# A change to a kernel

A Trainium2 kernel in raw Bass. Each change is traced through the code before it is run; then its result is given, and at the end why.

## The inputs

From the reference program:

~~~python
kernel_name = 'mk_early_fusion_d1_tok_img1024_r4_3ef7e2'
~~~

The reference program's inputs, by name, type and shape:

~~~text
x: float32 [4, 1, 512, 256]
txt: float32 [4, 32, 256]
L0_tok_w_qkv: float32 [768, 256]
L0_tok_b_qkv: float32 [768]
L0_tok_w_out: float32 [256, 256]
L0_tok_b_out: float32 [256]
L0_attn_W1: float32 [256, 768]
L0_attn_b1: float32 [768]
L0_attn_W2: float32 [256, 256]
L0_attn_b2: float32 [256]
L0_ffn_router_weight: float32 [32, 256]
L0_ffn_e_score_correction_bias: float32 [32]
L0_ffn_gate_up_proj: float32 [32, 256, 256]
L0_ffn_down_proj: float32 [32, 256, 128]
L0_ffn_shared_gate: float32 [512, 256]
L0_ffn_shared_up: float32 [512, 256]
L0_ffn_shared_down: float32 [256, 512]
~~~

## The kernel

This version passes the check below. Parts that the changes do not touch are left out, as marked.

~~~python
from contextlib import ExitStack
import concourse.bass as bass
from concourse import mybir
ALU = mybir.AluOpType
ACT = mybir.ActivationFunctionType
AX = mybir.AxisListType
F32 = mybir.dt.float32
BF16 = mybir.dt.bfloat16
I32 = mybir.dt.int32
U32 = mybir.dt.uint32
P = 128
NB, S_IMG, S_TXT, D = 4, 512, 32, 256
# ... lines 13 to 15 left out
HEADS, HD = 16, 16
GROUPS, GH = 4, 4
KC = D // P
PARTS = 3
STACK = 6 * HD
# ... lines 21 to 25 left out
class Turns:
    def __init__(self, banks, segments):
        self.place, self.per = {}, {}
        before = [0] * banks
        for segment, names in segments:
            count = [0] * banks
            for i, name in enumerate(names):
# ... lines 33 to 43 left out
def attention_layer(nc, tag, causal, xT, w_qk, b_qk, w_v, b_v, w_o, b_o, consts, qk_dram, residual, txt, y_dram,
                    ynT_dram, yn_dram=None, router=None, odds_dram=None, following=None, projected=False):
    S = S_ALL if causal else S_IMG
    TAIL = S - S_IMG
    KT = S_IMG // P
    VT = KT + (1 if causal else 0)
    R = STACK + 2
    G = GROUPS
    ORDER = (0, 2, 1, 3)
    if causal:
        max_units = [(0, (0, 1, 2, 3)), (1, (0, 1)), (1, (2, 3))] + \
            [(i, (h,)) for i in (2, 3) for h in range(GH)] + [("tail", 0), ("tail", 1)]
    else:
        max_units = [(i, (h,)) for i in range(KT) for h in range(GH)]
    if causal:
        score_units = [(0, (h,)) for h in range(GH)] + [(1, (h,)) for h in range(GH)] + \
            [(2, (0, 1)), (2, (2, 3)), (3, (0, 1, 2, 3)), ("tail", 0), ("tail", 1)]
# ... lines 61 to 66 stand in the diff
    def score_steps(g):
        out, at = [], 0
        for j in range(KT):
            ahead = min(SU, units_of[j][-1] + 3)
            out += [("s", g, u) for u in range(at, ahead)] + [("av", g, j)]
            at = max(at, ahead)
        out += [("s", g, u) for u in range(at, SU)]
        return out + ([("ot", g)] if TAIL else [])
    def output_steps():
        c = [("ct", i) for i in range(len(v_pairs))]
        p = [("cp", i) for i in range(len(v_pairs))]
        return [c[0], c[1], p[0]] + ([c[2], p[1], p[2]] if len(c) > 2 else [p[1]])
    def norm_steps():
        return [x for i in range(len(v_pairs)) for x in (("nm", i), ("nx", i))] + \
            ([("lg",)] if router is not None else []) + [("store_norm",)]
    def project_steps(tail=TAIL):
        return ([("qt",)] if tail else []) + [("qk", m) for m in range(4)]
    def projected_width(segment):
        return S_ALL if segment == "last" else S
    def turned(db, g):
        return [("on", db, g)] + ([("nt", db, g)] if TAIL else [])
    def body_steps(first, last):
        out = []
# ... lines 90 to 104 stand in the diff
                    put(0.6, 1.0, project_steps())
                elif following:
                    put(0.6, 1.0, project_steps(S_TXT))
            else:
                if k < 3 or not last:
                    put(0.05, 0.15, [("tr", (k + 1) // G, (k + 1) % G)])
                put(0.15, 0.3, turned(0, k - 1))
                if k == 1 and not first:
                    put(0.1, 0.8, norm_steps())
                if not last:
                    put(0.3 if k == 1 else 0.0, 0.4 if k == 1 else 0.01, [("load", 1, k - 1)])
                    if k == 1:
# ... lines 117 to 126 stand in the diff
                 norm_steps())]
    MISC_KINDS = ("tr", "ot", "on", "nt", "qt", "qk", "v", "ct", "cp", "nx", "lg", "text")
    misc = Turns(2, [(n, [x for x in xs if x[0] in MISC_KINDS]) for n, xs in segments])
    scores = Turns(3, [(n, [x for x in xs if x[0] == "s"]) for n, xs in segments])
    ctx = ExitStack()
    with ctx:
        def sb(name, shape, dt):
            return ctx.enter_context(nc.sbuf_tensor(f"{tag}_{name}", shape, dt))
        def ps(name, shape, dt):
            return ctx.enter_context(nc.psum_tensor(f"{tag}_{name}", shape, dt))
        def sem(name):
            return ctx.enter_context(nc.semaphore(f"{tag}_{name}"))
        wqk = sb("wqk", [P, KC, 2 * D], F32)
        bqk = sb("bqk", [P, 4], F32)
# ... lines 141 to 144 left out
        ident_bf = sb("ident_bf", [P, P], BF16)
        ident_f = sb("ident_f", [P, P], F32)
        mask_q = sb("mask_q", [P, P], BF16)
        mask_k = sb("mask_k", [P, P], BF16)
        mask_qt = sb("mask_qt", [P, S_TXT], BF16)
# ... lines 150 to 152 left out
        q_stack = sb("q_stack", [P, G, GH, S], BF16)
        k_stack = sb("k_stack", [P, G, GH, S], BF16)
# ... lines 155 to 157 left out
        v_ones = sb("v_ones", [P, VT, G, GH, 32], F32)
# ... lines 159 to 167 left out
        o_inv = sb("o_inv", [P, G, VT, GH], F32)
# ... lines 169 to 172 left out
        y_rows = sb("y_rows", [P, VT, D], F32)
        stats = sb("stats", [P, VT, 6], F32)
        mean_var = sb("mean_var", [P, VT, 2], F32)
        eps = sb("eps", [P, 2], F32)
        minus_half = sb("minus_half", [P, 2], F32)
        shifted = sb("shifted", [P, VT], F32)
        rstd = sb("rstd", [P, VT], F32)
        yn = sb("yn", [P, VT, D], F32)
        ynT = sb("ynT", [P, KC, VT * P], F32)
        w_router = sb("router", [P, KC, E], F32)
        odds = sb("odds", [P, VT, E], F32)
        mx = [ps(f"mx{i}", [P, 512], F32) for i in range(2)]
        sc = [ps(f"sc{i}", [P, 512], F32) for i in range(3)]
# ... lines 186 to 191 stand in the diff
        s_xv = sem("x_for_v_loaded")
        s_stack = [sem(f"stack{g}_loaded") for g in range(G)]
        s_mrow = [sem(f"max_rows{g}_loaded") for g in range(G)]
        s_qk_stored = [sem(f"qk_of_groups{2 * i}{2 * i + 1}_stored") for i in range(2)]
        s_mx_ready = sem("max_scores_ready")
        s_mx_free = sem("max_banks_free")
        s_sc_ready = [sem(f"scores{i}_ready") for i in range(3)]
        s_exp = [sem(f"scores{i}_exp_done") for i in range(3)]
        s_av_done = sem("probs_used")
        s_o_read = sem("o_read")
        s_ms_ready = [sem(f"misc{i}_ready") for i in range(2)]
        s_ms_read = [sem(f"misc{i}_read") for i in range(2)]
        s_negt = sem("neg_max_tail_done")
# ... lines 205 to 207 left out
        s_rest = sem("qk_rest_ready")
        s_mid = sem("qk_mid_ready")
        s_low = sem("qk_low_ready")
        s_inv = sem("o_inverse_ready")
        s_res = sem("residual_loaded")
        s_base = sem("base_ready")
        s_out = sem("rows_stored")
        s_stats = sem("stats_done")
        s_dve = sem("vector_waited")
        s_sp = sem("sync_waited")
        s_set = sem("norm_constants_set")
        s_mv = sem("mean_var_done")
        s_shift = sem("variance_shifted")
        s_rstd = sem("inverse_deviation_ready")
        s_yn = sem("normalized_rows_ready")
        s_yn_out = sem("normalized_rows_stored")
        s_txt = sem("text_loaded")
# ... lines 225 to 231 stand in the diff
        def run(eng, handle):
            for segment, steps in segments:
                if segment == "middle":
                    with eng.Fori(1, NB - 1) as b:
                        for x in steps:
                            handle(segment, b, x)
                else:
                    b = {"prologue": -1, "first": 0, "last": NB - 1, "epilogue": NB}[segment]
                    for x in steps:
                        handle(segment, b, x)
        def width(j):
# ... lines 243 to 250 stand in the diff
                if x[0] == "text":
                    bank, n = misc.of(segment, b, x)
                    sp.wait_ge(s_ms_read[bank], n + 1)
                    y_b = y_dram.rearrange("(b s) d -> b s d", b=NB)
                    sp.dma_start(y_b[:, S_IMG:S_ALL, :], txt).then_inc(s_txt_out, 16)
                    for c in range(KC):
                        sp.dma_start(ynT_rows[:, c, :].rearrange("p (b s) -> p b s", b=NB)[:, :, S_IMG:S_ALL],
                                     ynT[:, c, 0:P].rearrange("p (b s) -> p b s", b=NB)).then_inc(s_txt_out, 16)
                elif x[0] == "store_norm":
                    bank, n = misc.of(segment, b, ("nx", NP_ - 1) if router is None else ("lg",))
                    sp.wait_ge(s_ms_read[bank], n + 1)
                    sp.sem_inc(s_sp, 1)
                    sp.dma_start(ynT_rows[:, :, bass.ds(b * S_ALL - S_ALL, S)], ynT[:, :, 0:S]).then_inc(s_yn_out, 16)
                    if yn_dram is not None:
# ... lines 265 to 267 left out
                        sp.dma_start(yn_b[S_IMG:S, 0:D], yn[0:TAIL, KT, :]).then_inc(s_yn_out, 16)
# ... lines 269 to 271 left out
                        sp.dma_start(odds_b[S_IMG:S, :], odds[0:TAIL, KT, :]).then_inc(s_yn_out, 16)
                elif x[0] == "load_x":
                    if segment != "prologue":
                        sp.wait_ge(s_high, b * 4 + 4)
                    if segment == "last":
                        sp.dma_start(wqk[:], following[0]).then_inc(s_first, 16)
                        sp.dma_start(bqk[:], following[1]).then_inc(s_first, 16)
                        sp.wait_ge(s_yn_out, 2 * YN)
                        sp.wait_ge(s_txt_out, 16 * (1 + KC))
                        sp.dma_start(xb[:], ynT_rows[:, :, 0:S_ALL]).then_inc(s_xb, 16)
                    else:
                        sp.dma_start(xb[:, :, 0:S], x_dram[:, :, bass.ds(b * S + S, S)]).then_inc(s_xb, 16)
                elif x[0] == "load_xv":
                    if segment != "prologue":
                        bank, n = misc.of(segment, b, ("v", NP_ - 1))
# ... lines 287 to 296 stand in the diff
                elif x[0] == "load_res":
                    sp.wait_ge(s_base, b)
                    rows = residual[bass.ds(b * S_ALL - S_ALL, S_ALL), :]
                    sp.dma_start(res[:, 0:KT, :], rows[0:S_IMG, :].rearrange("(t p) d -> p t d", p=P)
                                 ).then_inc(s_res, 16)
                    sp.dma_start(res[0:TAIL, KT, :], rows[S_IMG:S, :]).then_inc(s_res, 16)
                elif x[0] == "qk":
                    m = ORDER[x[1]]
                    sp.wait_ge(s_low, b * 4 + (x[1] + 5))
                    if segment == "last":
                        dst = following[2][m // 2, 0:1, m % 2]
                    else:
                        dst = qk_dram[m // 2, bass.ds(b + 1, 1), m % 2]
                    sp.dma_start(dst.rearrange("b c p t -> p (b c) t"), qk_part[:, m, :, 0:projected_width(segment)]
                                 ).then_inc(s_qk_stored[m % 2], 16)
                elif x[0] == "load":
                    _, db, g = x
                    if segment != "prologue":
                        sp.wait_ge(s_av_done, b * (G * KT) + (KT + (g + 1) * KT * db))
# ... lines 316 to 320 left out
                    for at, n in ((0, 3), (3, 2), (5, 1)):
                        r = slice(HD * at, HD * (at + n))
                        sp.dma_start(q_stack[r, g].rearrange("p h t -> p (h t)"), q[0:n]
                                     ).then_inc(s_stack[g], 16)
                        sp.dma_start(k_stack[r, g].rearrange("p h t -> p (h t)"),
                                     k[3 - n:4 - n].to_broadcast([n, HD, GH * S])).then_inc(s_stack[g], 16)
                elif x[0] == "tr":
# ... lines 328 to 330 left out
                    for part in range(2):
                        sp.dma_start(q_stack[STACK + part:STACK + part + 1, g, :, 0:S_IMG],
                                     max_rows[GH * part:GH * part + GH, g % 2, :]).then_inc(s_mrow[g], 16)
                        if TAIL:
                            sp.dma_start(q_stack[STACK + part:STACK + part + 1, g, :, S_IMG:S],
                                         max_rows_t[part:part + 1, g % 2, :].rearrange("p (h q) -> p h q", h=GH)
                                         ).then_inc(s_mrow[g], 16)
                elif x[0] == "cp":
# ... lines 339 to 344 left out
                        sp.dma_start(y_b[P * lo:P * full, :].rearrange("(t p) d -> p t d", p=P),
                                     y_rows[:, lo:full, :]).then_inc(s_out, 16)
                    else:
                        sp.dma_start(y_b[S_IMG:S, :], y_rows[0:TAIL, KT, :]).then_inc(s_out, 16)
            if txt is not None:
                sp.dma_start(y_rows[:, 0, :], txt.rearrange("b s d -> (b s) d")).then_inc(s_txt, 16)
            run(sp, handle)
            sp.wait_ge(s_out, 16 + 16 * NP_ * NB)
            sp.wait_ge(s_yn_out, YN * (NB + 1))
            if following:
                for stored in s_qk_stored:
                    sp.wait_ge(stored, 32 * (NB + 1))
            if txt is not None:
                sp.wait_ge(s_txt_out, 16 * (1 + KC))
        @block.tensor
        def _(pe):
            pe.wait_ge(s_first, 32)
            def handle(segment, b, x):
                kind = x[0]
                if kind in MISC_KINDS:
                    bank, n = misc.of(segment, b, x)
                    pe.wait_ge(s_ms_read[bank], n)
                    m_, done = ms[bank], s_ms_ready[bank]
                    m_bf = m_[:, :].bitcast(BF16)
                if kind == "mx":
# ... lines 370 to 376 stand in the diff
                    out = mx[(g * MU + u) % 2]
                    if i == "tail":
                        lo, w = (0, S_IMG) if hs == 0 else (S_IMG, TAIL)
                        for h in range(GH):
                            r = slice(32 * h, 32 * h + 32)
                            mm = pe.matmul(out[r, 0:w], q_stack[0:STACK, g, h, S_IMG:S],
                                           k_stack[0:STACK, g, h, lo:lo + w], start=True, stop=(hs == 0))
                            if hs == 1:
                                mm = pe.matmul(out[r, 0:w], ident_bf[:, 0:32], mask_qt[:, :], start=False, stop=True)
                    else:
                        w = P * (i + 1) if causal else S_IMG
                        for n_, h in enumerate(hs):
                            mm = pe.matmul(out[:, n_ * w:n_ * w + w], q_stack[0:STACK, g, h, P * i:P * i + P],
                                           k_stack[0:STACK, g, h, 0:w], start=True, stop=not causal)
                            if causal:
                                mm = pe.matmul(out[:, n_ * w + w - P:n_ * w + w], ident_bf[:, :], mask_q[:, :],
                                               start=False, stop=True)
                    mm.then_inc(s_mx_ready, 1)
                elif kind == "tr":
                    _, db, g = x
                    pe.wait_ge(s_mpart, b * G + (db * G + g + 1))
                    for i in range(KT):
                        mm = pe.transpose(m_bf[0:2 * GH, P * i:P * i + P],
                                          max_part[:, g % 2, i, :, :].rearrange("p a h -> p (a h)"), ident_bf[:, :])
                    if TAIL:
                        mm = pe.transpose(m_bf[0:2, 512:640], max_part_t[:, g % 2, :], ident_bf[:, :])
                    mm.then_inc(done, 1)
                elif kind == "s":
# ... lines 405 to 410 stand in the diff
                    bank, n = scores.of(segment, b, x)
                    pe.wait_ge(s_exp[bank], n)
                    out = sc[bank]
                    if (j, hs) == ("tail", 0):
                        for jj in range(KT):
                            for h in range(GH):
                                o = P * jj + 32 * h
                                mm = pe.matmul(out[:, o:o + 32], k_stack[0:R, g, h, P * jj:P * jj + P],
                                               q_stack[0:R, g, h, S_IMG:S], start=True, stop=True)
                    elif j == "tail":
                        for h in range(GH):
                            o = 32 * h
                            pe.matmul(out[0:32, o:o + 32], k_stack[0:R, g, h, S_IMG:S],
                                      q_stack[0:R, g, h, S_IMG:S], start=True, stop=False)
                            mm = pe.matmul(out[0:32, o:o + 32], ident_bf[:, 0:32], mask_k[:, 0:32],
                                           start=False, stop=True)
                    else:
                        w = width(j)
                        for n_, h in enumerate(hs):
                            o = n_ * w
                            mm = pe.matmul(out[:, o:o + w], k_stack[0:R, g, h, P * j:P * j + P],
                                           q_stack[0:R, g, h, S_IMG - w:S_IMG], start=True, stop=not causal)
                            if causal:
                                mm = pe.matmul(out[:, o:o + P], ident_bf[:, :], mask_k[:, :], start=False, stop=True)
                    mm.then_inc(s_sc_ready[bank], 1)
                elif kind == "av":
# ... lines 437 to 440 left out
                    if j == 0:
                        pe.wait_ge(s_o_read, b * G + (g + 1))
# ... lines 443 to 447 left out
                    for u in units_of[j]:
                        for n_, h in enumerate(score_units[u][1]):
# ... lines 450 to 453 left out
                elif kind == "ot":
# ... lines 455 to 458 left out
                    for jj in range(KT + 1):
                        for h in range(GH):
                            w = P if jj < KT else TAIL
                            mm = pe.matmul(m_[32 * h:32 * h + 32, 0:32], v_ones[0:w, jj, g, h, :],
                                           probs_t[0:w, P * jj + 32 * h:P * jj + 32 * h + 32], start=(jj == 0),
                                           stop=(jj == KT), skip_group_check=True)
                    mm.then_inc(done, 1)
                elif kind == "on":
                    _, db, g = x
                    pe.wait_ge(s_o_read, b * G + (db * G + g + 2))
                    for t in range(KT):
                        mm = pe.transpose(m_[:, P * t:P * t + P], o_raw[:, g % 2, P * t:P * t + P], ident_f[:, :])
                    mm.then_inc(done, 1)
                elif kind == "nt":
                    g = x[2]
                    pe.transpose(m_[0:TAIL, 0:P], o_raw[:, g % 2, S_IMG:S], ident_f[:, :]).then_inc(done, 1)
                elif kind in ("qt", "qk"):
                    if kind == "qt" or x[1] == 0:
                        if segment == "last":
                            pe.wait_ge(s_first, 64)
                        pe.wait_ge(s_xb, b * 16 + 32)
                    for m in (range(4) if kind == "qt" else (ORDER[x[1]],)):
                        lo, w = (S_IMG, S_TXT) if kind == "qt" else (0, S_IMG)
                        o = S_TXT * m if kind == "qt" else 0
                        for c in range(KC):
                            mm = pe.matmul(m_[:, o:o + w], wqk[:, c, P * m:P * m + P], xb[:, c, lo:lo + w],
                                           start=(c == 0), stop=(c == KC - 1))
                    mm.then_inc(done, 1)
                elif kind == "v":
                    lo, hi = v_pairs[x[1]]
                    if lo == 0:
                        pe.wait_ge(s_xv, b * 16 + 16)
                    for t in range(lo, hi):
                        w = P if t < KT else TAIL
                        o = D * (t - lo)
                        for c in range(KC):
# ... lines 495 to 497 left out
                elif kind == "ct":
                    lo, hi = v_pairs[x[1]]
                    if lo == 0:
                        for y in turned(-1, 3):
                            bank2, n2 = misc.of(segment, b, y)
                            pe.wait_ge(s_ms_read[bank2], n2 + 1)
                    for t in range(lo, hi):
                        for c in range(KC):
                            o = D * (t - lo) + P * c
                            mm = pe.transpose(m_[:, o:o + P], o_rows[:, t, P * c:P * c + P], ident_f[:, :])
                    mm.then_inc(done, 1)
                elif kind == "lg":
                    bank2, n2 = misc.of(segment, b, ("nx", NP_ - 1))
                    pe.wait_ge(s_ms_read[bank2], n2 + 1)
                    for t in range(VT):
                        w = P if t < KT else TAIL
                        for c in range(KC):
                            mm = pe.matmul(m_[0:w, E * t:E * t + E], ynT[:, c, P * t:P * t + w], w_router[:, c, :],
                                           start=(c == 0), stop=(c == KC - 1))
                    mm.then_inc(done, 1)
# ... lines 518 to 523 stand in the diff
                        pe.wait_ge(s_yn, (b - 1) * VT + (hi + YN0))
                    for t in range(lo, hi):
                        for c in range(KC):
                            o = D * (t - lo) + P * c
                            mm = pe.transpose(m_[:, o:o + P], yn[:, t, P * c:P * c + P], ident_f[:, :])
                    mm.then_inc(done, 1)
                elif kind == "cp":
                    lo, hi = v_pairs[x[1]]
                    bank2, n2 = misc.of(segment, b, ("ct", x[1]))
                    pe.wait_ge(s_ms_read[bank2], n2 + 1)
                    for t in range(lo, hi):
                        w = P if t < KT else TAIL
                        o = D * (t - lo)
                        for c in range(KC):
                            mm = pe.matmul(m_[0:w, o:o + D], oT[:, t, c, 0:w], wo[:, c, :], start=(c == 0),
                                           stop=(c == KC - 1))
                    mm.then_inc(done, 1)
            run(pe, handle)
        @block.scalar
        def _(act):
            act.wait_ge(s_first, 32)
            def handle(segment, b, x):
                kind = x[0]
                if kind in MISC_KINDS:
                    bank, n = misc.of(segment, b, x)
                    m_, read = ms[bank], s_ms_read[bank]
                if kind == "qt":
                    if segment != "prologue":
                        for stored in s_qk_stored:
                            act.wait_ge(stored, b * 32 + 32)
                    act.wait_ge(s_ms_ready[bank], n)
                    if segment == "last":
                        act.wait_ge(s_first, 64)
                    for m in range(4):
                        i = nc.scalar.activation(qk_full[:, m, S_IMG:S_ALL], m_[:, S_TXT * m:S_TXT * m + S_TXT],
                                                 ACT.Identity, bias=bqk[:, m:m + 1])
                    i.then_inc(read, 1)
                elif kind == "qk":
                    step = x[1]
                    m = ORDER[step]
                    if segment != "prologue":
                        for stored in s_qk_stored:
                            act.wait_ge(stored, b * 32 + 32)
                    act.wait_ge(s_ms_ready[bank], n)
                    nc.scalar.activation(qk_full[:, m, 0:S_IMG], m_[:, :], ACT.Identity,
                                         bias=bqk[:, m:m + 1]).then_inc(read, 1)
                    act.wait_ge(read, n + 1)
                    wd = projected_width(segment)
                    nc.scalar.activation(qk_part[:, m, 0, 0:wd], qk_full[:, m, 0:wd], ACT.Copy).then_inc(s_high, 1)
                    for ss in ((step - 1,) if step < 3 else (2, 3)):
                        if ss >= 0:
                            act.wait_ge(s_rest, b * 4 + (ss + 5))
                            nc.scalar.activation(qk_part[:, ORDER[ss], 1, 0:wd], qk_rest[:, ORDER[ss], 0:wd],
                                                 ACT.Copy).then_inc(s_mid, 1)
                elif kind == "tr":
                    _, db, g = x
                    act.wait_ge(s_ms_ready[bank], n)
                    act.wait_ge(s_mrow[(g + 2) % G], b * MROW + (16 + MROW * (db + (1 if g >= 2 else 0))))
                    if TAIL:
                        nc.scalar.copy(max_rows_t[:, g % 2, :], m_[:, :].bitcast(BF16)[0:2, 512:640])
                    nc.scalar.copy(max_rows[:, g % 2, :], m_[:, :].bitcast(BF16)[0:2 * GH, 0:512]).then_inc(read, 1)
                elif kind == "s":
# ... lines 586 to 595 left out
                    else:
                        act.wait_ge(s_av_done, b * (G * KT) + (g * KT + j + 1))
# ... lines 598 to 600 left out
                elif kind == "av" and x[2] == KT - 1:
                    g = x[1]
                    act.wait_ge(s_av_done, b * (G * KT) + ((g + 1) * KT + KT))
                    nc.scalar.copy(o_raw[:, g % 2, 0:S_IMG], ob[:, :]).then_inc(s_o_read, 1)
                elif kind == "ot":
                    g = x[1]
                    act.wait_ge(s_ms_ready[bank], n)
                    nc.scalar.copy(o_raw[:, g % 2, S_IMG:S], m_[:, 0:TAIL]).then_inc(read, 1)
                elif kind == "lg":
# ... lines 610 to 612 left out
                    nc.scalar.activation(odds[0:TAIL, KT, :], m_[0:TAIL, E * KT:E * VT], ACT.Exp, scale=-1.0
                                         ).then_inc(read, 1)
                elif kind in ("nx", "text"):
                    lo, hi = v_pairs[x[1]] if kind == "nx" else (0, 1)
                    act.wait_ge(s_ms_ready[bank], n)
                    if kind == "nx":
                        act.wait_ge(s_yn_out, (b - 1) * YN + YN)
                        if txt is not None:
                            act.wait_ge(s_txt_out, 16 * (1 + KC))
                    nc.scalar.copy(ynT[:, :, P * lo:P * hi].rearrange("p c (t q) -> p t c q", q=P),
                                   m_[:, 0:D * (hi - lo)].rearrange("p (t c q) -> p t c q", c=KC, q=P)
                                   ).then_inc(read, 1)
                elif kind == "ct":
                    lo, hi = v_pairs[x[1]]
                    act.wait_ge(s_ms_ready[bank], n)
                    w = P if hi <= KT else TAIL
                    nc.scalar.copy(oT[:, lo:hi, :, 0:w], m_[:, 0:D * (hi - lo)].rearrange(
                        "p (t c q) -> p t c q", c=KC, q=P)[:, :, :, 0:w]).then_inc(read, 1)
# ... lines 631 to 636 stand in the diff
            pool.sem_inc(s_yn_out, YN)
            for q in (*s_exp, s_o_read, *s_ms_read, s_base):
                pool.sem_inc(q, 1)
            pool.sem_inc(s_mx_free, 2)
            if projected:
                for q in (s_high, s_rest, s_mid, s_low):
                    pool.sem_inc(q, 4)
                pool.sem_inc(s_xb, 16)
                for q in s_qk_stored:
                    pool.sem_inc(q, 32)
            pool.sem_inc(s_av_done, KT)
            for q in (*s_mrow, s_out):
                pool.sem_inc(q, 16)
            pool.wait_ge(s_const, CONSTS)
            pool.wait_ge(s_set, 2)
            def handle(segment, b, x):
                if x[0] in ("cp", "text"):
                    lo, hi = v_pairs[x[1]] if x[0] == "cp" else (0, 1)
                    if x[0] == "cp":
                        pool.wait_ge(s_mv, (b - 1) * VT + (hi + YN0))
                    else:
                        pool.wait_ge(s_mv, 1)
                    nc.gpsimd.tensor_tensor(shifted[:, lo:hi], mean_var[:, lo:hi, 1], eps[:, 0:hi - lo], ALU.add
                                            ).then_inc(s_shift, 1)
                    if x[0] == "cp":
                        pool.wait_ge(s_shift, (b - 1) * NP_ + (x[1] + 1 + YN0))
                    else:
                        pool.wait_ge(s_shift, 1)
                    nc.gpsimd.tensor_tensor(rstd[:, lo:hi], shifted[:, lo:hi], minus_half[:, 0:hi - lo], ALU.pow
                                            ).then_inc(s_rstd, 1)
                elif x[0] == "qk":
                    step = x[1]
# ... lines 669 to 673 left out
                    for ss in ((step - 1,) if step < 3 else (2, 3)):
                        if ss >= 0:
                            mm = ORDER[ss]
                            pool.wait_ge(s_mid, b * 4 + (ss + 5))
                            nc.gpsimd.tensor_tensor(qk_part[:, mm, 2, 0:wd], qk_rest[:, mm, 0:wd],
                                                    qk_part[:, mm, 1, 0:wd],
                                                    ALU.subtract).then_inc(s_low, 1)
                elif x[0] == "load_res":
                    pool.wait_ge(s_out, (b - 1) * (16 * NP_) + 16)
                    pool.wait_ge(s_res, b * 32)
                    nc.gpsimd.tensor_tensor(base[:, 0:KT, :], res[:, 0:KT, :],
                                            bo[:, None, :].to_broadcast([P, KT, D]), ALU.add)
                    nc.gpsimd.tensor_tensor(base[0:TAIL, KT, :], res[0:TAIL, KT, :], bo[0:TAIL, :],
                                            ALU.add).then_inc(s_base, 1)
# ... lines 688 to 694 stand in the diff
            dve.wait_ge(s_const, CONSTS)
            dve.wait_ge(s_preset, 3 + (1 if TAIL else 0))
            def statistics(lo, hi, before):
                for t in range(lo, hi):
                    nc.vector.bn_stats(stats[:, t, :], y_rows[:, t, :]).then_inc(s_stats, 1)
                dve.wait_ge(s_stats, before + (hi - lo))
                dve.sem_inc(s_dve, 1)
                for t in range(lo, hi):
                    nc.vector.bn_aggr(mean_var[:, t, :], stats[:, t, :]).then_inc(s_mv, 1)
            def normalize(lo, hi):
                for t in range(lo, hi):
                    nc.vector.tensor_scalar(yn[:, t, :], y_rows[:, t, :], mean_var[:, t, 0:1], rstd[:, t:t + 1],
                                            ALU.subtract, ALU.mult).then_inc(s_yn, 1)
            def handle(segment, b, x):
                kind = x[0]
                if kind in MISC_KINDS:
                    bank, n = misc.of(segment, b, x)
                    m_, read = ms[bank], s_ms_read[bank]
                if kind == "mx":
                    _, db, g, u = x
                    i, hs = max_units[u]
                    dve.wait_ge(s_mx_ready, b * (G * MU) + ((db * G + g) * MU + u + 1))
                    src = mx[(g * MU + u) % 2]
                    if i == "tail":
                        w = S_IMG if hs == 0 else TAIL
                        nc.vector.tensor_reduce(neg_max_t[:, g % 2, hs:hs + 1], src[:, 0:w], AX.X, ALU.max,
                                                negate=True).then_inc(s_mx_free, 1)
                    else:
                        w = P * (i + 1) if causal else S_IMG
                        nc.vector.tensor_reduce(
                            neg_max[:, g % 2, i, hs[0]:hs[0] + len(hs)],
                            src[:, 0:w * len(hs)].rearrange("p (h k) -> p h k", h=len(hs)), AX.X, ALU.max,
                            negate=True).then_inc(s_mx_free, 1)
                    if u == MU - 1:
                        dve.wait_ge(s_mx_free, b * (G * MU) + (2 + (db * G + g + 1) * MU))
                        nc.vector.tensor_copy(max_part[:, g % 2, :, 0, :], neg_max[:, g % 2]).then_inc(s_mhigh, 1)
                        k = 2 if TAIL else 1
                        if TAIL:
                            nc.vector.tensor_tensor(neg_max_t[:, g % 2, 2:3], neg_max_t[:, g % 2, 0:1],
                                                    neg_max_t[:, g % 2, 1:2], ALU.min).then_inc(s_negt, 1)
                            dve.wait_ge(s_negt, b * G + (db * G + g + 1))
                            nc.vector.tensor_copy(max_part_t[:, g % 2, 0:1], neg_max_t[:, g % 2, 2:3]
                                                  ).then_inc(s_mhigh, 1)
                        dve.wait_ge(s_mhigh, b * (G * k) + (db * G + g + 1) * k)
                        if TAIL:
# ... lines 740 to 743 left out
                elif kind in ("on", "nt"):
                    _, db, g = x
                    k = 2 if TAIL else 1
                    count = (db * G + g) * k + (1 if kind == "on" else 2)
                    r, lo, hi = (slice(0, P), 0, KT) if kind == "on" else (slice(0, TAIL), KT, VT)
# ... lines 749 to 751 left out
                    dve.wait_ge(s_inv, b * (G * k) + count)
# ... lines 753 to 755 left out
                elif kind == "v":
                    lo, hi = v_pairs[x[1]]
                    dve.wait_ge(s_ms_ready[bank], n)
                    for t in range(lo, hi):
                        w = P if t < KT else TAIL
                        o = D * (t - lo)
                        i = nc.vector.tensor_tensor(
                            v_ones[0:w, t, :, :, 0:HD],
                            m_[0:w, o:o + D].rearrange("p (g h d) -> p g h d", g=G, h=GH),
                            bv[0:w, :].rearrange("p (g h d) -> p g h d", g=G, h=GH), ALU.add)
                    i.then_inc(read, 1)
                elif kind == "cp":
                    lo, hi = v_pairs[x[1]]
                    dve.wait_ge(s_ms_ready[bank], n)
                    if lo == 0:
                        dve.wait_ge(s_out, (b - 1) * (16 * NP_) + 16)
                        if residual is not None:
                            dve.wait_ge(s_base, b + 1)
                    for t in range(lo, hi):
                        w = P if t < KT else TAIL
                        o = D * (t - lo)
                        i = nc.vector.tensor_tensor(y_rows[0:w, t, :], m_[0:w, o:o + D],
                                                    bo[0:w, :] if residual is None else base[0:w, t, :], ALU.add)
# ... lines 779 to 781 left out
                elif kind == "text":
                    dve.wait_ge(s_txt, 16)
# ... lines 784 to 793 left out
def attention_inputs(w_cols, b_cols, w_rows, b_out):
# ... lines 795 to 797 left out
    wqk = w[:, :, 0:2].reshape(D, GROUPS, GH, 2, HD).transpose(0, 3, 1, 4, 2)
    bqk = b[:, 0:2].reshape(GROUPS, GH, 2, HD).transpose(2, 0, 3, 1)
    out = {"wqk": wqk.reshape(KC, P, 2 * D).transpose(1, 0, 2),
           "bqk": bqk.reshape(4, P).T,
# ... lines 802 to 806 left out
def constants():
# ... lines 808 to 810 left out
    c = {"ident_f": np.eye(P, dtype=f), "ident_bf": np.eye(P, dtype=f).astype(bf)}
    later = np.where(i[None, :] > i[:, None], f(-1e30), f(0))
    c["mask_q"] = later.astype(bf)
    c["mask_k"] = later.T.astype(bf)
    qt = np.zeros((P, S_TXT), f)
    qt[0:S_TXT] = later[0:S_TXT, 0:S_TXT]
    c["mask_qt"] = qt.astype(bf)
    return c
def experts_layer(nc, h_dram, xnT_dram, xn_dram, odds_dram, slots_dram, w, out):
    ctx = ExitStack()
    with ctx:
        def sb(name, shape, dt, where=ctx):
            return where.enter_context(nc.sbuf_tensor(f"e_{name}", shape, dt))
        def sem(name):
            return ctx.enter_context(nc.semaphore(f"e_{name}"))
# ... lines 826 to 831 left out
        with ExitStack() as early:
# ... lines 833 to 867 left out
            (s_in, s_x, s_xn_out, s_const, s_shared, s_down_in, s_odds, s_v, s_chosen, s_pos, s_onehot, s_table, s_table_read, s_rows_out, s_rows_in,
# ... lines 869 to 879 left out
            def _(sp):
# ... lines 881 to 885 left out
                for dst, src in ((idf, w["ident_f"]), (before, w["before"]), (ones, w["ones_bf"]),
                                 (iota_bf, w["iota_bf"]), (token, w["token"]), (spare, w["spare"])):
                    sp.dma_start(dst[:], src).then_inc(s_const, 16)
# ... lines 889 to 955 left out
            def _(pe):
                def gate_up(c):
                    at, wd = chunks[c]
                    for f in range(F):
                        n = F * c + f
                        pe.wait_ge(s_hid, n + 1)
                        for half in range(2):
                            for ch in range(KC):
                                mm = pe.matmul(bank[2 * (n % 2) + half][:, 0:wd],
                                               s_gu[:, ch, SHARED * half + P * f:SHARED * half + P * f + P],
                                               xT[:, ch, at:at + wd], start=(ch == 0), stop=(ch == KC - 1))
# ... lines 967 to 981 left out
                pe.wait_ge(s_const, 16 * 6)
# ... lines 983 to 1009 left out
            def _(dve):
# ... lines 1011 to 1037 left out
                dve.wait_ge(s_const, 16 * 6)
# ... lines 1039 to 1136 left out
        def _(pool):
# ... lines 1138 to 1161 left out
            def step(i, k, rows=True, results=True, first=False, shared=False):
# ... lines 1163 to 1175 left out
                if results:
                    pool.wait_ge(q_yr, n + 1)
                    if not first:
# ... lines 1179 to 1182 left out
            step(0, 1, first=True)
# ... lines 1184 to 1262 left out
        def _(act):
# ... lines 1264 to 1270 left out
            def result(n, k, first=False):
                act.wait_ge(q_y, n + 1)
                act.wait_ge(q_gain, n + 1)
                if not first:
# ... lines 1275 to 1282 left out
            def two_steps(i, shared, first=False):
                for k in range(2):
# ... lines 1285 to 1290 left out
                    result(n, k, first)
            two_steps(0, True, first=True)
# ... lines 1293 to 1300 left out
        def _(dve):
# ... lines 1302 to 1331 left out
            def two_steps(i, shared, first=False):
                for k in range(2):
                    n = 2 * i + k
                    limit(n + 1, 1 - k)
                    stage(n + 1, 1 - k, added=not first)
# ... lines 1337 to 1341 left out
                if shared:
                    dve.wait_ge(q_sy, i + 1)
                    if not first:
                        dve.wait_ge(q_sadd, 16 * i)
                    v.tensor_scalar(s_rows[:, :], tp[:, 0, 0:D], 1.0, None, ALU.mult).then_inc(q_srows, 1)
            two_steps(0, True, first=True)
# ... lines 1348 to 1355 left out
def expert_inputs(router_weight, e_bias, gate_up, down, shared_gate, shared_up, shared_down):
    import numpy as np
    return {
        "router": router_weight.T.reshape(KC, P, E).transpose(1, 0, 2),
# ... lines 1360 to 1377 left out
ATTENTION = ("wqk", "bqk", "wv", "bv", "wo", "bo")
def early_fusion(nc, a, out):
# ... lines 1380 to 1390 left out
    attention_layer(nc, "t", False, a["xT"], *(a["t_" + n] for n in ATTENTION), a, qk_t, None, a["txt"], h1,
                    xn1T, following=(a["a_wqk"], a["a_bqk"], qk_a))
    attention_layer(nc, "a", True, xn1T, *(a["a_" + n] for n in ATTENTION), a, qk_a, h1, None, h2, xn2T, xn2,
                    a["router"], odds, projected=True)
    experts_layer(nc, h2, xn2T, xn2, odds, slots, a, out)
def kernel(x, txt, L0_tok_w_qkv, L0_tok_b_qkv, L0_tok_w_out, L0_tok_b_out, L0_attn_W1, L0_attn_b1, L0_attn_W2,
# ... lines 1397 to 1402 left out
    arrays = {"xT": n(x).reshape(NB * S_IMG, D).T, "txt": n(txt)}
# ... lines 1404 to 1420 left out
~~~

## The check

Each version is built for the chip and then run in the instruction-level simulator with its race detector on. The run must end, and the outputs must be finite and agree with the reference within bounds. A version can fail by a data race, a semaphore race, a deadlock, NaN or inf, wrong values, a read of memory that it has not written, or a refusal by the build. The simulator fills memory that was never written with NaN and refuses most reads of bytes that still belong to an earlier tile.

## Change 1, to the kernel above

~~~diff
--- before.py
+++ after.py
@@ -61,6 +61,7 @@
     else:
         score_units = [(j, (h,)) for j in range(KT) for h in range(GH)]
     MU, SU = len(max_units), len(score_units)
+    AHEAD = 4
     units_of = [[u for u, (j, _) in enumerate(score_units) if j == jj] for jj in range(KT)]
     NPROB = sum(len(us) for us in units_of)
     v_pairs = [(t, min(t + 2, VT)) for t in range(0, VT, 2)]
@@ -90,15 +91,21 @@
         for k in range(G):
             score = score_steps(k)
             at = [((i + 0.5) / len(score), x) for i, x in enumerate(score)]
-            if k < 2 or not last:
-                at += [((i + 0.5) / MU, ("mx", k // 2, (k + 2) % G, u)) for i, u in enumerate(range(MU))]
+            maxima = [("mx", k // 2, (k + 2) % G, u) for u in range(MU)] if k < 2 or not last else []
+            if first and k == 0:
+                second = [("mx", 0, 1, u) for u in range(AHEAD, MU)]
+                at += [(0.5 * (i + 0.5) / len(second), x) for i, x in enumerate(second)]
+                at += [(0.5 + 0.5 * (i + 0.5) / MU, x) for i, x in enumerate(maxima)]
+            else:
+                at += [((i + 0.5) / MU, x) for i, x in enumerate(maxima)]
             def put(lo, hi, steps):
                 at.extend((lo + (hi - lo) * (i + 0.5) / len(steps), x) for i, x in enumerate(steps))
             if k == 0:
                 put(0, 0.01, ([("load_x",)] if not last or following else []) + ([("load", 0, 3)] if not first else []) +
                     ([("load_res",)] if residual is not None and not first else []))
                 put(0.01, 0.15, [("v", i) for i in range(len(v_pairs))])
-                put(0.1, 0.3, [("tr", 0, 1)] + (turned(-1, 3) if not first else []))
+                put(0.5 if first else 0.1, 0.51 if first else 0.3,
+                    [("tr", 0, 1)] + (turned(-1, 3) if not first else []))
                 if not first:
                     put(0.3, 0.7, output_steps())
                 if not last:
@@ -117,10 +124,10 @@
                         put(0.0, 0.01, [("load_xv",)])
             out += [x for _, x in sorted(at, key=lambda y: y[0])]
         return out
-    prologue = ([("load", 1, 0), ("load_xv",)] + [("load", 1, g) for g in range(1, G)] if projected else
+    prologue = ([("load", 1, 0), ("load", 1, 1), ("load_xv",), ("load", 1, 2), ("load", 1, 3)] if projected else
                 [("load_x",), ("load_xv",)] + project_steps() + [("load", 1, g) for g in range(G)]) + \
-        [("mx", 1, 0, u) for u in range(MU)] + [("mx", 1, 1, u) for u in range(MU // 2)] + [("tr", 1, 0)] + \
-        [("mx", 1, 1, u) for u in range(MU // 2, MU)] + ([("text",)] if residual is None else [])
+        [("mx", 1, 0, u) for u in range(MU)] + [("mx", 1, 1, u) for u in range(AHEAD)] + [("tr", 1, 0)] + \
+        ([("text",)] if residual is None else [])
     segments = [("prologue", prologue), ("first", body_steps(True, False)), ("middle", body_steps(False, False)),
                 ("last", body_steps(False, True)),
                 ("epilogue", ([("load_res",)] if residual is not None else []) + turned(-1, 3) + output_steps() +
@@ -186,6 +193,7 @@
         ob = ps("ob", [P, 512], F32)
         ms = [ps(f"ms{i}", [P, 512], F32) for i in range(2)]
         s_first = sem("qk_weights_loaded")
+        s_small = sem("maxima_constants_loaded")
         s_const = sem("constants_loaded")
         s_preset = sem("presets_done")
         s_xb = sem("x_loaded")
@@ -225,7 +233,7 @@
         s_txt_out = sem("text_stored")
         YN0 = 1 if txt is not None else 0
         YN = 16 * (1 + (4 if yn_dram is not None else 0))
-        CONSTS = 16 * (9 + (1 if router is not None else 0))
+        CONSTS = 16 * (6 + (1 if router is not None else 0))
         MROW = 16 * (4 if TAIL else 2)
         NP_ = len(v_pairs)
         block = ctx.enter_context(nc.Block())
@@ -243,8 +251,17 @@
             return S_IMG - (P * j if causal else 0)
         @block.sync
         def _(sp):
-            for dst, src in ((wqk, w_qk), (bqk, b_qk)):
-                sp.dma_start(dst[:], src).then_inc(s_first, 16)
+            def load_small():
+                for dst, src in ((ident_bf, consts["ident_bf"]), (mask_q, consts["mask_q"]),
+                                 (mask_qt, consts["mask_qt"])):
+                    sp.dma_start(dst[:], src).then_inc(s_small, 16)
+            def load_weights():
+                for dst, src in ((wqk, w_qk), (bqk, b_qk)):
+                    sp.dma_start(dst[:], src).then_inc(s_first, 16)
+            if projected:
+                load_small()
+            else:
+                load_weights()
             x_dram = xT.rearrange("(c p) t -> p c t", p=P)
             ynT_rows = ynT_dram.rearrange("(c p) t -> p c t", p=P)
             def handle(segment, b, x):
@@ -287,10 +304,12 @@
                         sp.wait_ge(s_ms_ready[bank], n)
                     sp.dma_start(xv[:], x_dram[:, :, bass.ds(b * S + S, S)]).then_inc(s_xv, 16)
                     if segment == "prologue":
+                        if projected:
+                            load_weights()
+                        else:
+                            load_small()
                         for dst, src in ((wv, w_v), (bv, b_v), (wo, w_o), (bo, b_o),
-                                         (ident_bf, consts["ident_bf"]), (ident_f, consts["ident_f"]),
-                                         (mask_q, consts["mask_q"]), (mask_k, consts["mask_k"]),
-                                         (mask_qt, consts["mask_qt"])):
+                                         (ident_f, consts["ident_f"]), (mask_k, consts["mask_k"])):
                             sp.dma_start(dst[:], src).then_inc(s_const, 16)
                         if router is not None:
                             sp.dma_start(w_router[:], router).then_inc(s_const, 16)
@@ -370,7 +389,7 @@
                     _, db, g, u = x
                     i, hs = max_units[u]
                     if segment == "prologue" and u == 0:
-                        pe.wait_ge(s_const, CONSTS)
+                        pe.wait_ge(s_small, 16 * 3)
                     if u == 0:
                         pe.wait_ge(s_stack[g], b * (16 * 6) + (db + 1) * (16 * 6))
                     pe.wait_ge(s_mx_free, b * (G * MU) + ((db * G + g) * MU + u + 1))
@@ -405,6 +424,7 @@
                     _, g, u = x
                     j, hs = score_units[u]
                     if segment == "first" and (g, u) == (0, 0):
+                        pe.wait_ge(s_const, CONSTS)
                         pe.wait_ge(s_preset, 3 + (1 if TAIL else 0))
                     if u == 0:
                         pe.wait_ge(s_mrow[g], b * MROW + (16 + MROW))
@@ -518,6 +538,7 @@
                 elif kind in ("nx", "text"):
                     if kind == "text":
                         lo, hi = 0, 1
+                        pe.wait_ge(s_const, CONSTS)
                         pe.wait_ge(s_yn, 1)
                     else:
                         lo, hi = v_pairs[x[1]]
@@ -631,6 +652,7 @@
             run(act, handle)
         @block.gpsimd
         def _(pool):
+            pool.memset(k_stack[STACK:R], 1.0).then_inc(s_preset, 1)
             pool.memset(v_ones[:], 1.0).then_inc(s_preset, 1)
             pool.memset(eps[:], LN_EPS).then_inc(s_set, 1)
             pool.memset(minus_half[:], -0.5).then_inc(s_set, 1)
@@ -688,7 +710,6 @@
             run(pool, handle)
         @block.vector
         def _(dve):
-            nc.vector.memset(k_stack[STACK:R], 1.0).then_inc(s_preset, 1)
             nc.vector.memset(o_rows[:], 0.0).then_inc(s_preset, 1)
             if TAIL:
                 nc.vector.memset(y_rows[:, KT, :], 0.0).then_inc(s_preset, 1)
~~~

### Trace

1. The diff, hunk by hunk.
- `AHEAD = 4`: new constant.
- `body_steps`: for `first`, k = 0, adds `("mx", 0, 1, u)` for u = 4..MU-1 in positions 0–0.5 and moves group 2's maxima to 0.5–1.0. Touches PSUM `mx[0..1]`, `s_mx_ready`, `s_mx_free`, `s_stack[2]`.
- `("tr", 0, 1)` moves to 0.505 in `first`. Touches misc turns, `s_mpart`, `s_mrow`.
- Prologue: `load_xv` comes after `("load", 1, 1)` when projected; group 1's maxima stop at u = 3.
- New semaphore `s_small`; `CONSTS` goes from 9 to 6 DMAs (plus router).
- Sync queue: `load_small` (`ident_bf`, `mask_q`, `mask_qt`) and `load_weights` (`s_first`) swap places by `projected`.
- PE: the prologue maxima wait on `s_small >= 48`; `s_const` waits are added at the first `s` step and at `text`.
- The `k_stack[STACK:R]` memset moves from VectorE to GpSimd.

2. Maxima counts. Layer t has MU = 16; layer a has MU = 3 + 8 + 2 = 13. The wait is `b * (G * MU) + ((db * G + g) * MU + u + 1)`. Old (b = -1, db = 1, g = 1) gives MU + u + 1, and new (b = 0, db = 0, g = 1) gives the same. With the preset 2 on `s_mx_free`, the overall unit n = MU + u waits for n + 1, so units up to n - 2 are reduced, and the bank `(g * MU + u) % 2` is unchanged. In layer a `second` has 9 units, last at 0.5·8.5/9 = 0.472; group 2 starts at 0.5 + 0.25/13 = 0.519. In layer t there are 12 units, last at 0.479, then 0.516. The sequence stays contiguous. At u = MU-1 the waits give 2 + 2·MU on `s_mx_free`, 2k on `s_mhigh` and 2 on `s_negt`, equal to the old values. The wait on `s_stack[1]` at u == 0 stays in the prologue, earlier on PE.

3. Does the moved `tr` deadlock? PE waits `s_mpart >= 0 + 2`, produced after unit MU-1 of group 1, which now lies before 0.505 on both queues. That is why it had to move. The prologue's `("tr", 1, 0)` waits for -4 + 4 + 0 + 1 = 1, from group 0 only. ACT at `tr` g = 1, b = 0 waits `s_mrow[3] >= 16`, the preset. `max_part[:, g % 2]` slot 0 is rewritten by group 2 at position near 1.0; `("tr", 1, 0)` read it earlier on PE than the matmuls whose `s_mx_ready` releases that write. `Turns` recounts banks from the new order. On the sync queue `tr` at 0.505 precedes the `qk` stores at 0.6+, which it also preceded before. Group 1's scores begin at k = 1 with `s_mrow[1]`, after it.

4. `s_const`: wv, bv, wo, bo, ident_f, mask_k are six DMAs, 96; with the router 112. `CONSTS` = 16·6 or 16·7 agrees. `s_small` receives three increments of 16, and PE waits for the full 48. Both are totals, which the Trainium skill (DMA: Bandwidth & Descriptors) names as the only value that means all data landed.

5. The removed block is PE's prologue wait on `s_const`. What PE reads before the new waits has to be listed. In the prologue, `mx` reads `ident_bf`, `mask_q`, `mask_qt` and `tr` reads `ident_bf`: all under `s_small`. The non-causal layer uses no masks, and still waits at u == 0 before `tr`. `text` reads `ident_f` and has its own new wait. In layer t, `text` is in the prologue (`residual is None`), so PE has passed `s_const` before `first` starts. In layer a there is no `text`, and the only wait is at `("s", 0, 0)`.

6. Order of `v` and `s` in layer a, `first`, k = 0. SU = 4 + 4 + 2 + 1 + 2 = 13; `score_steps` adds 4 `av` and 1 `ot`, 18 steps. The first `s` sits at 0.5/18 = 0.0278. VT = 5 gives three `v_pairs`; `put(0.01, 0.15, ...)` places v0 at 0.01 + 0.14·0.5/3 = 0.0333, v1 at 0.08, v2 at 0.127. The first unit of `second` is at 0.5·0.5/9 = 0.0278, a tie with the first `s` that does not matter, as `mx` needs no `s_const`. So `pe.wait_ge(s_const, CONSTS)` is executed before v0 reads `wv`. In layer t the 20 steps put `s` at 0.025 and v0 at 0.045. The suspicion of an unguarded `wv` read closes by 0.0055 of position. `mask_k`, `ident_f`, `wo`, `w_router` are read later still. VectorE and GpSimd keep their opening `s_const` waits for `bv` and `bo`.

7. `s_first` in layer a. PE and ACT open with `wait_ge(s_first, 32)`. `load_weights` now runs inside the prologue's `load_xv`, after loads 0 and 1. Those loads skip the `s_av_done` wait in the prologue. Lines 316 to 320 are left out; in the passing order a `load` already ran ahead of the constants' DMAs, and the printed presets (`s_qk_stored` 32, `s_xb` 16) come from GpSimd before its `s_const` wait, so nothing printed makes the sync queue wait on PE or ACT before `load_weights`. The total is 32, and layer a has no `following`, so `("qt",)` in `last` with the wait for 64 does not occur. In layer t the weights load first as before, and the second pair in `last` is untouched. One cost only: PE starts later than `s_small` alone would permit.

8. Group 1 loads now precede `load_xv`; groups 2 and 3 follow. Each has its own `s_stack[g]`, waited at -96 + 192 = 96 in the prologue and at 96 for group 2 in `first`. Six DMAs per load give 96.

9. The moved memset. STACK = 96, R = 98: partitions 96–97 of an SBUF bf16 tile, starting on a quadrant boundary. The Trainium skill (GPSIMD Engine Reference) lists `memset` as a GpSimd operation and bars only PSUM. `s_preset` still totals 3, plus 1 with TAIL: `k_stack` and `v_ones` from GpSimd, `o_rows` and `y_rows` from VectorE. Both waiters, PE at the first `s` and `dve.wait_ge(s_preset, 3 + ...)`, use the total, and both engines incremented it before. Readers of rows 96–97 are the `s` matmuls (`k_stack[0:R]`), after that wait; `mx` reads `0:STACK`. The loads write rows up to 16·6 = 96, disjoint from the memset. Its neighbour on GpSimd writes `v_ones`, another tile. The free size is 16·544 = 8704 elements in layer a, the same pattern that VectorE took.

10. `v` at 0.033–0.127 and `av` j = 0 keep their relative positions; the misc step after v2 changes, but each misc step waits `s_ms_read[bank] >= n` by the recomputed turn. The middle loop's turns depend on the counts per segment; `first` holds the same misc steps in another order, so the totals stand. One new semaphore per layer is negligible against 256 on the core, of which some are reserved.

11. No fault was found. The riskiest new access is v0's read of `wv` in the projected layer, which has lost the prologue wait; it is closed by `pe.wait_ge(s_const, CONSTS)` at `("s", 0, 0)`, sorted at 0.0278 ahead of 0.0333. The remaining doubt lies in lines left out (the `av`, `tr` and `load` waits). The version is expected to pass.

Verdict before the run: it passes the check (chance of passing: 85 in 100).

### Result

The version failed with a data race.

~~~text
RaceCondition: Serialization hazard (Pool instruction with Q7 core 0 writing SBUF partitions 96-111 then Pool instruction with Q7 core 6 writing SBUF partitions 96-111): the earlier instruction is Pool instruction #5 and engine Pool is only synchronized with Pool instructions through #4 when the current instruction issues; two Q7 cores both reading, or both writing, the same 16 SBUF partitions at the same time can corrupt data and hang the Pool engine (seen on trn2 hardware). Make the Pool engine wait for the earlier instruction's completion before it issues the current one.
Earlier instruction:
I-3224 :  PL Memset out=[dt.bfloat16@t_k_stack_set+786432:[[8192, 2], [1, 8192]]] mode=Const constant=16256  update:S[t_presets_done]++1
Current instruction:
I-3225 :  PL Memset out=[dt.float32@t_v_ones_set:[[2048, 128], [1, 2048]]] mode=Const constant=1065353216  update:S[t_presets_done]++1
~~~

## Trying a fix

The message pairs Pool instruction #5, layer t's memset of `k_stack[STACK:R]`, with the next memset, of `v_ones`. Cores are counted from an operand's start partition. The first starts at 786432 / 8192 = 96 with 2 partitions, so core 0 writes in block 96-111. `v_ones` starts at 0 with 128 partitions, so core 6 (16·6 = 96) writes that block. Separate tiles do not help. The line that change 1 moved to GpSimd set it off; step 9 checked only the tiles. Pool must wait for #5's own completion. A count of 1 on `s_preset` cannot say so, as VectorE also raises it, so a semaphore of its own is waited for and `s_preset` raised afterwards. A wait right behind #5 also covers `eps` and `minus_half`. Other printed Pool computations start at partition 0.

~~~diff
--- before.py
+++ after.py
@@ -195,4 +195,5 @@
         s_first = sem("qk_weights_loaded")
         s_small = sem("maxima_constants_loaded")
+        s_kset = sem("k_ones_set")
         s_const = sem("constants_loaded")
         s_preset = sem("presets_done")
@@ -653,5 +654,7 @@
         @block.gpsimd
         def _(pool):
-            pool.memset(k_stack[STACK:R], 1.0).then_inc(s_preset, 1)
+            pool.memset(k_stack[STACK:R], 1.0).then_inc(s_kset, 1)
+            pool.wait_ge(s_kset, 1)
+            pool.sem_inc(s_preset, 1)
             pool.memset(v_ones[:], 1.0).then_inc(s_preset, 1)
             pool.memset(eps[:], LN_EPS).then_inc(s_set, 1)
~~~

Pool cannot issue the `v_ones` memset before `s_kset` shows the `k_stack` memset complete. `s_preset` still reaches 3, or 4 with TAIL, and its moved increment follows that wait, so PE's reads of rows 96-97 stay ordered. Nothing holds the memset back, so no deadlock is added. One more semaphore per layer is small against the 256 on the core, of which some are reserved. The main risk is a later fault in the reordered maxima or constant loads, which this early stop may have hidden. Chance of passing: 86 in 100.

The patched version stopped with an error in the simulator.

~~~text
RuntimeError: Attempt to update semaphore #151 e_y_weighed but uncleared and last updated by t_text_loaded
~~~

### A second try, on top of the first

The Pool race is no longer reported and the run reaches an `e_` semaphore, so the first cause stands; the patch fell short on semaphores. #151 is updated as `e_y_weighed` while still uncleared from `t_text_loaded`. Likely the numbers are handed out onwards and a third set runs out, taking numbers that layer t released. `s_small` and `s_kset` added two per layer, four in all. The passing version's count is a total known to fit. So `s_kset` goes: `s_set` counts the `k_stack` memset first, and its total rises from 2 to 3. For `s_small`, each layer gives up one that it never uses in printed lines: `s_negt` without TAIL (layer t), `s_txt` without `txt` (layer a). Both counts then equal the passing version's.

~~~diff
--- before.py
+++ after.py
@@ -195,5 +195,4 @@
         s_first = sem("qk_weights_loaded")
         s_small = sem("maxima_constants_loaded")
-        s_kset = sem("k_ones_set")
         s_const = sem("constants_loaded")
         s_preset = sem("presets_done")
@@ -211,5 +210,5 @@
         s_ms_ready = [sem(f"misc{i}_ready") for i in range(2)]
         s_ms_read = [sem(f"misc{i}_read") for i in range(2)]
-        s_negt = sem("neg_max_tail_done")
+        s_negt = sem("neg_max_tail_done") if TAIL else None
         s_mhigh = sem("max_high_done")
         s_mpart = sem("max_parts_done")
@@ -231,5 +230,5 @@
         s_yn = sem("normalized_rows_ready")
         s_yn_out = sem("normalized_rows_stored")
-        s_txt = sem("text_loaded")
+        s_txt = sem("text_loaded") if txt is not None else None
         s_txt_out = sem("text_stored")
         YN0 = 1 if txt is not None else 0
@@ -654,6 +653,6 @@
         @block.gpsimd
         def _(pool):
-            pool.memset(k_stack[STACK:R], 1.0).then_inc(s_kset, 1)
-            pool.wait_ge(s_kset, 1)
+            pool.memset(k_stack[STACK:R], 1.0).then_inc(s_set, 1)
+            pool.wait_ge(s_set, 1)
             pool.sem_inc(s_preset, 1)
             pool.memset(v_ones[:], 1.0).then_inc(s_preset, 1)
@@ -674,5 +673,5 @@
                 pool.sem_inc(q, 16)
             pool.wait_ge(s_const, CONSTS)
-            pool.wait_ge(s_set, 2)
+            pool.wait_ge(s_set, 3)
             def handle(segment, b, x):
                 if x[0] in ("cp", "text"):
~~~

Each attention layer now holds as many semaphores as in the passing version, so the numbers left for the experts are unchanged. Pool still waits for the `k_stack` memset before `v_ones`; the two later increments of `s_set` follow that wait, so its count of 1 cannot be reached by them. Printed uses of `s_negt` and `s_txt` stand under TAIL, `txt` or the `text` step. A left-out use, or a later fault hidden so far, remains the risk. Chance of passing: 86 in 100.

The patched version passed the check.

The run confirms that the Pool pair is now ordered and the semaphore error gone; the version was not run on a chip. The patch cures the fault and keeps the move to GpSimd. It makes Pool's later instructions wait for the first memset; moving that memset back to VectorE was another place. How numbers are handed out was a guess. No run tested the `s_negt` and `s_txt` hunks alone, so their need is unproven.

## Why change 1 failed

Two Q7 cores must not both read, or both write, the same 16 partitions at once, even in different tiles; this rule comes from the message. The Trainium skill (GPSIMD Engine Reference) says that consecutive Pool instructions are no barrier between cores. In the passing kernel VectorE ran the `k_stack` memset, so this Pool pair did not exist.

The first try met a second rule: a semaphore must not be updated under a new name while it still holds an uncleared update made under an old one. Added semaphores therefore count over the whole kernel, not layer by layer. That error was seen with `s_kset` present; no run shows whether change 1 alone would have met it.

The message says that such a Pool pair can corrupt data and hang the Pool engine, as seen on trn2 hardware, so a run on a chip could do either; this version was not run on one.

The trace in hindsight. Step 9 went wrong at "Its neighbour on GpSimd writes `v_ones`, another tile." It assumed that disjoint bytes make two Pool instructions safe in queue order. It cited the GPSIMD page for `memset` and PSUM only, and passed over that page's warning about consecutive Pool instructions.

The printed code showed the sign: a Pool operand with a high start partition, followed without a wait by one that spans all partitions. The question of which core serves each was never put.

Step 11 therefore named the `wv` read as the riskiest access instead of the moved memset. The counts of steps 2, 4 and 8 hold. One remark in step 6 is false: in layer a the `("s", 0, 0)` step itself reads `mask_k`, behind the new `s_const` wait and ahead of v0's read of `wv`; the read is still guarded. Step 10 is wrong that the misc steps of `first` come in another order: `("tr", 0, 1)` moves from 0.2 to 0.505, and no other misc step lies between these positions, so the misc turns are unchanged.

Step 10 called one new semaphore per layer "negligible against 256", and the first try's forecast repeated the argument for one more. Neither counted what the whole kernel holds, and the first try's run failed on a semaphore still uncleared from layer t. The patched version holds as many per attention layer as the passing kernel.

To carry over. When an instruction is moved to GpSimd, count the cores of its operands and of the Pool instructions around it from each operand's start partition. Check whether two different cores both read, or both write, the same group of 16 partitions, in any tile, without a wait on the earlier instruction's completion between them. Before a change or a repair adds a semaphore, count those of the whole kernel.
